# A change to a kernel

A Trainium2 kernel in raw Bass. Each change is traced through the code before it is run; then its result is given, and at the end why.

## The inputs

The reference program's inputs, by name, type and shape:

~~~text
x: float32 [64, 64, 1024]
itok_B_3_7: int32 [64]
itok_B_4_50: int32 [64]
L0_cond_A: float32 [8, 1024, 16]
L0_cond_B: float32 [8, 16, 1024]
L0_ffn_W_base: float32 [1024, 1024]
L0_ffn_b_base: float32 [1024]
L0_ffn_lora_A: float32 [16, 8, 1024]
L0_ffn_lora_B: float32 [16, 1024, 8]
L0_ffn_router_W: float32 [16, 1024]
L0_ffn_router_b: float32 [16]
L0_ffn_domain_prior: float32 [16]
L0_ffn_active: int32 [4]
L1_cond_A: float32 [64, 1024, 16]
L1_cond_B: float32 [64, 16, 1024]
L1_ffn_W: float32 [1024, 1024]
L1_ffn_b: float32 [1024]
L1_ffn_A: float32 [4, 8, 1024]
L1_ffn_Bm: float32 [4, 1024, 8]
L1_ffn_Wr: float32 [4, 1024]
~~~

## The kernel

This version passes the check below. Parts that the changes do not touch are left out, as marked.

~~~python
from contextlib import ExitStack
import concourse.bass as bass
from concourse import mybir
F32 = mybir.dt.float32
F32R = mybir.dt.float32r
BF16 = mybir.dt.bfloat16
I32 = mybir.dt.int32
ALU = mybir.AluOpType
ACT = mybir.ActivationFunctionType
AX = mybir.AxisListType
P = 128
D = 1024
KT = D // P
SEQS = 64
LEN = 64
RANK = 16
GROUP = 8
STEPS = SEQS // GROUP
TOK = GROUP * LEN
HALF = TOK // 2
HSEQ = GROUP // 2
HR_ = HSEQ * RANK
ADAPT0 = 8
EXP = 4
ER = 8
LR = EXP * ER
FC = EXP * (ER + 1)
# ... lines 28 to 30 left out
TT = TOK // P
SLOT = KT * RANK
PACK = KT * (2 * ER + 1) + 2
SLOTS = 2 * CH
WIDE = D + FC
WIDE_PARTS = ((slice(0, 384), 0), (slice(768, WIDE), 1), (slice(384, 768), 2))
F_PART = 1
F_AT = D - 768
QUARTERS = (2, 3, 0, 1)
# ... lines 40 to 47 stand in the diff
        def sb(name, shape, dt=F32):
            return ctx.enter_context(nc.sbuf_tensor(name, shape, dt))
        def split(name, shape):
            return sb(name + "_hi", shape, F32R), sb(name + "_lo", shape, F32R)
        def sem(name):
            return ctx.enter_context(nc.semaphore(name))
# ... lines 54 to 58 left out
        x_second = tuple(nc.alloc_sbuf_tensor_at(f"x_second_{n}", [P, KT, HALF], F32R,
                                                 offset=xraw1_at + i * KT * HALF * 4)
# ... lines 61 to 69 left out
        w1s_at = nc.sbuf_base
        w1s = (w1s_hi, sb("w1s_lo", [P, KT, WIDE], F32R))
        a0_plain = nc.alloc_sbuf_tensor_at("a0_plain", [P, KT, ADAPT0 * RANK], F32, offset=a1s_at)
        w0_plain = nc.alloc_sbuf_tensor_at("w0_plain", [P, KT, WIDE], F32, offset=w1s_hi_at)
# ... lines 74 to 109 stand in the diff
        a0raw = a0_plain[:].rearrange("p k n -> p (k n)")
# ... lines 111 to 117 stand in the diff
        exp1_raw = cm[:, 0:KT * FC].rearrange("p (k c) -> p k c", c=FC)
        ps_p, ps_s, ps_z, ps_h, ps_t = (bank(n) for n in ("ps_p", "ps_s", "ps_z", "ps_h", "ps_t"))
        ps_d = [bank(f"ps_d{i}") for i in range(3)]
        ids_in, ident_in, marks_in, exp0_in, exp1_sem, rows_in, a0_in = (
            sem(n) for n in ("ids_in", "ident_in", "marks_in", "exp0_in", "exp1_in", "rows_in", "a0_in"))
        w0_in = [sem(f"w0_in{i}") for i in range(KT)]
        w1_in = [sem(f"w1_in{i}") for i in range(KT)]
        x_in_sem = [sem(f"x_in{i}") for i in range(CH)]
        x0_in = [sem(f"x0_in{i}") for i in range(CH)]
        gathered = sem("gathered")
        first_gathered = [sem(f"first_gathered{i}") for i in range(2)]
        stored = [sem(f"stored{i}") for i in range(CH)]
        init_done = sem("init_done")
        small_hi, small_lo, rows_hi, rows_lo, w1_hi, w1_lo = (
# ... lines 132 to 145 stand in the diff
        z_sum, q_done, qm_done, c1_done, c1_hi, c1_lo = (
            sem(n) for n in ("z_sum", "q_done", "qm_done", "c1_done", "c1_hi", "c1_lo"))
        d_done, d_out = sem("d_done"), sem("d_out")
# ... lines 149 to 165 left out
        def after_step(eng, signal, count):
            if not (isinstance(count, int) and count == 0):
                eng.wait_ge(signal, count)
        @block.sync
        def _(sp):
# ... lines 171 to 179 left out
            def gather(picks, seqs, signal=gathered):
                for b in seqs:
                    n0, n1 = picks[b]
                    sp.dma_start(b0raw[:, b, :],
                                 b0_tab[bass.ds(n0, 1)].rearrange("a p n -> p (a n)")).then_inc(signal, 16)
                    sp.dma_start(abraw[:, b, :, :].rearrange("p a n -> p (a n)"),
                                 ab1_tab[bass.ds(n1, 1)].rearrange("a p n -> p (a n)")).then_inc(signal, 16)
# ... lines 187 to 225 left out
            for i in range(CH - 1):
                sp.wait_ge(stored[i], 16 * STEPS)
            sp.wait_ge(stored[CH - 1], 16 * (STEPS - 1 + KC))
        @block.tensor
        def _(pe):
            def product(acc, left, right, first=True, final=True):
                (lh, ll), (rh, rl) = left, right
                pe.matmul(acc, lh, rh, start=first, stop=False, skip_group_check=True)
                pe.matmul(acc, lh, rl, start=False, stop=False, skip_group_check=True)
                return pe.matmul(acc, ll, rh, start=False, stop=final, skip_group_check=True)
            def stacked(acc, high, low, right, first=True, final=True):
                n = right.shape[-1]
                pe.matmul(acc, high, right.rearrange("p a n -> p (a n)"), start=first, stop=False,
                          skip_group_check=True)
                return pe.matmul(acc[:, 0:n], low, right[:, 0, :], start=False, stop=final,
                                 skip_group_check=True)
            def part(pair, *index):
                return tuple(t[index] for t in pair)
            ALL = slice(None)
            def wide_product(n, adapters, weights, k):
                cols, at = WIDE_PARTS[n]
                return product(ps_d[at][:, 0:cols.stop - cols.start], part(adapters, ALL, k, ALL),
                               part(weights, ALL, k, cols), k == 0, k == KT - 1)
            def project(g, half):
                first = isinstance(g, int) and g == 0
# ... lines 251 to 254 left out
                for kc in range(CH):
# ... lines 256 to 261 left out
                    for k in range(KC * kc, KC * (kc + 1)):
                        cols = tuple(t[:, k, 2 - 2 * half:4 - 2 * half, :].rearrange("p a n -> p (a n)")
                                     for t in bst)
                        mm = product(ps_p[:, half * HALF:(half + 1) * HALF], cols, part(source, ALL, k, ALL),
                                     k == 0, k == KT - 1)
# ... lines 267 to 273 stand in the diff
            stay_busy(9)
            pe.wait_ge(a0_in, 16)
            for k in range(KT):
# ... lines 277 to 279 left out
            pe.wait_ge(exp0_in, 16 * EXP)
            for k in range(KT):
                mm = plain(ps_d[2][:, 0:FC], a0_plain[:, k, :], exp0_zl[:, :, k, :], k)
            mm.then_inc(m0_done, 1)
            stay_busy(7)
            def turn_m0():
                for banks, m0 in (((ps_s, ps_t), m0s[0]), ((ps_z, ps_h), m0s[1])):
                    for k in range(KT):
                        mm = pe.transpose(banks[k // 4][:, (k % 4) * P:(k % 4 + 1) * P],
                                          m0[:, k * P:(k + 1) * P].bitcast(F32), ident[:])
                    mm.then_inc(m0t_done, 1)
# ... lines 291 to 413 stand in the diff
            def copy(dst, src):
                return act.activation(dst, src, ACT.Copy)
            def split_x(g, par, half, chunks=range(CH)):
                n = 2 * g + half
                for i in chunks:
                    act.wait_ge(x_in_sem[i], 16 * g)
                    act.wait_ge(x_used, CH * n + (i + 1 - CH))
                    copy(xs[0][:, KC * i:KC * (i + 1), :],
                         xraw[par][:, KC * i:KC * (i + 1), half * HALF:(half + 1) * HALF]).then_inc(x_hi, 1)
            def split_b(g, quarters=QUARTERS):
                if not (isinstance(g, int) and g == 0):
                    act.wait_ge(gathered, 16 * 2 * GROUP * g)
                for q in quarters:
                    copy(b_quarter(bst[0], q), b_raw(q)).then_inc(b_hi, 1)
            def split_a(g):
# ... lines 429 to 442 stand in the diff
            act.wait_ge(bias_step, 1)
            act.activation(cb[:, 1, :], cb[:, 0, :], ACT.Ln).then_inc(ln_done, 1)
            act.wait_ge(ln_done, 1)
            act.activation(ex[:, 0, :], cb[:, 1, :], ACT.Exp)
            act.wait_ge(exp1_sem, 32)
            copy(exp1_hi, exp1_raw).then_inc(small_hi, 1)
# ... lines 449 to 456 stand in the diff
                    for n in range(2):
                        copy(m0s[0][:, n * TOK:(n + 1) * TOK], ps_d[n][:]).then_inc(m0_hi, 1)
                    copy(f0s[:, 0, :], ps_d[2][:, 0:FC]).then_inc(m0_hi, 1)
                act.wait_ge(x0_in[i], 16)
# ... lines 461 to 466 stand in the diff
            split_a(0)
            for k in range(KT):
                act.wait_ge(w1_in[k], 16)
                copy(w1s[0][:, k, 0:D], w1raw[k]).then_inc(w1_hi, 1)
                if k == 1:
                    for n, (dst, banks) in enumerate(((hr_hi, (ps_s, ps_t)), (hr_lo, (ps_z, ps_h)))):
                        act.wait_ge(m0t_done, n + 1)
                        for h in range(2):
                            copy(dst[:, 4 * h:4 * h + 4, 0:P], banks[h][:].rearrange("p (k n) -> p k n", n=P)
# ... lines 476 to 487 stand in the diff
                    width = min(cols.stop, D) - cols.start
                    act.wait_ge(m1_done, 3 * g + n + 1)
# ... lines 490 to 515 stand in the diff
                if not last:
                    split_x(g + 1, 1 - par, 0, range(CH) if first else [2, 3])
                wide_high(2)
                if first:
                    split_b(g + 1, QUARTERS[2:4])
                if not last:
                    split_x(g + 1, 1 - par, 1, [0])
                act.wait_ge(c1_done, 2 * g + 1)
                for half in range(2):
# ... lines 525 to 539 stand in the diff
            def low(dst, whole, high):
# ... lines 541 to 553 stand in the diff
                for half in range(2):
# ... lines 555 to 566 stand in the diff
                    dve.wait_ge(b_hi, 4 * g + n + 1)
                    low(b_quarter(bst[1], q), b_raw(q), b_quarter(bst[0], q)).then_inc(b_lo, 1)
            def split_second_x(g, par, chunks):
                for i in chunks:
# ... lines 571 to 580 stand in the diff
                hr_hi[:, :, P:P + LR].rearrange("p k (e r) -> p e k r", e=EXP)).then_inc(small_lo, 1)
            dve.wait_ge(ln_done, 1)
            dve.tensor_tensor(cb[:, 0, :], cb[:, 1, :], exp0_routerb, ALU.add).then_inc(bias_step, 1)
            dve.wait_ge(small_hi, 3)
# ... lines 585 to 597 stand in the diff
                        cols = slice(n * TOK, (n + 1) * TOK)
                        dve.wait_ge(m0_hi, n + 1)
# ... lines 600 to 608 stand in the diff
                        xraw[0][:, KC * i:KC * (i + 1), half * HALF:(half + 1) * HALF],
                        dst[0][:, KC * i:KC * (i + 1), :]).then_inc(x_first_lo, 1)
            split_b(0)
            dve.wait_ge(a_hi, 1)
            low(a1s[1][:].rearrange("p k (b r) -> p b k r", b=GROUP), a_raw,
                a1s[0][:].rearrange("p k (b r) -> p b k r", b=GROUP)).then_inc(a_lo, 1)
            for k in range(KT):
# ... lines 616 to 634 stand in the diff
                    cols, at = WIDE_PARTS[n]
                    width = min(cols.stop, D) - cols.start
# ... lines 637 to 652 stand in the diff
                    dve.tensor_reduce(zs, ps_z[:, 0:TT * 2 * FC].rearrange("p (j a e c) -> p j e c a", j=TT,
                                                                           a=2, e=EXP),
                                      AX.X, ALU.add).then_inc(z_sum, 1)
                    dve.wait_ge(z_sum, 2 * g + layer + 1)
                    logits = zs[:, :, :, ER]
                    if layer == 0:
                        dve.tensor_tensor(lg[:], logits, cb[:, 0:1, :].to_broadcast([P, TT, EXP]), ALU.add
# ... lines 660 to 669 stand in the diff
                    dve.wait_ge(exp_done, 2 * g + layer + 1)
                    dve.tensor_reduce(rs[:, 0, :], ex[:], AX.X, ALU.add).then_inc(sm_step, 1)
                    dve.wait_ge(sm_step, at + 4)
                    dve.reciprocal(rs[:, 1, :], rs[:, 0, :]).then_inc(sm_step, 1)
                    dve.wait_ge(sm_step, at + 5)
                    dve.scalar_tensor_tensor(out=lg[:], in0=ex[:], scalar=2.0,
                                             in1=rs[:, 1, :].rearrange("p (j a) -> p j a", a=1)
# ... lines 677 to 694 stand in the diff
                if first:
                    split_b(g + 1, (0, 1))
# ... lines 697 to 711 stand in the diff
                if not last:
                    split_second_x(g + 1, 1 - par, [0, 1, 2])
                if last:
                    wide_low(2)
                softmax(1)
                if not last:
                    wide_low(2)
# ... lines 719 to 734 stand in the diff
            def low(dst, whole, high):
                return pool.tensor_tensor(dst, whole, high.bitcast(F32), ALU.subtract)
# ... lines 737 to 746 left out
            pool.dma_start(ident[:], identity).then_inc(ident_in, 16)
            pool.wait_ge(ids_in, 16)
            experts = nc.values_load_multi_w_load_instructions(
                ids[0:1, bass.ds(2 * SEQS, EXP)], (mybir.EngineType.Pool,), min_val=0, max_val=15)[1]
            for e, n in enumerate(experts):
                pool.dma_start(exp0_raw[:, e, :], exp0[bass.ds(n, 1)].rearrange("a p n -> p (a n)")
# ... lines 753 to 765 stand in the diff
            def body(g, par, last):
                if not last:
# ... lines 768 to 770 left out
def kernel(x, itok_B_3_7, itok_B_4_50, L0_cond_A, L0_cond_B, L0_ffn_W_base, L0_ffn_b_base, L0_ffn_lora_A,
# ... lines 772 to 784 left out
    rows = np.arange(P)
    seq_of_row, seq_of_col = rows % HR_ // RANK, np.arange(HALF) // LEN
    marks = np.concatenate([
        seq_of_row[:, None] == seq_of_col[None, :],
        np.where(rows[:, None] % RANK == rows[None, :] % RANK, rows[None, :] // RANK, -2),
    ], axis=1).astype(mybir.dt.np(BF16))
# ... lines 791 to 825 left out
~~~

## The check

Each version is built for the chip and then run in the instruction-level simulator with its race detector on. The run must end, and the outputs must be finite and agree with the reference within bounds. A version can fail by a data race, a semaphore race, a deadlock, NaN or inf, wrong values, a read of memory that it has not written, or a refusal by the build. The simulator fills memory that was never written with NaN and refuses most reads of bytes that still belong to an earlier tile.

## Change 1, to the kernel above

~~~diff
--- before.py
+++ after.py
@@ -40,8 +40,7 @@
 EPS = 1e-12
 L1ROWS = (slice(0, HR_), slice(HR_, P))
 L0ROWS = (slice(HR_, P), slice(0, HR_))
-E0ROWS = (slice(HR_, HR_ + LR), slice(0, LR))
-E1ROWS = (slice(HR_ + LR, P), slice(LR, 2 * LR))
+ELO = slice(2 * LR, 3 * LR)
 def two_layer_adapter_lora(nc, x_in, id0_row, all_ids, a0, b0_tab, ab1_tab, w0, w1, exp0, exp0_rows,
                            exp1_in, exp1_rows, bias, identity, marks, out):
     with ExitStack() as ctx:
@@ -74,36 +73,42 @@
         w1_plain = nc.alloc_sbuf_tensor_at("w1_plain", [P, KT, WIDE], F32, offset=w1s_at)
         m0s = split("m0s", [P, D])
         hr = sb("hr", [P, KT, 2, HC], F32R)
-        m1x_hi = sb("m1x_hi", [P, 2, D], F32R)
-        m1x_lo_at = nc.sbuf_base
-        m1x = (m1x_hi, sb("m1x_lo", [P, 2, D], F32R))
-        rows_plain = nc.alloc_sbuf_tensor_at("rows_plain", [P, D], F32, offset=m1x_lo_at)
-        k1 = split("k1", [P, TOK])
-        k2 = split("k2", [P, TOK])
-        c0s = split("c0s", [P, TOK])
+        res_at = nc.sbuf_base
+        res = sb("res", [P, 2, 2, D], F32R)
+        rows_plain = nc.alloc_sbuf_tensor_at("rows_plain", [P, D], F32, offset=res_at)
+        erows = sb("erows", [P, D], F32R)
+        cf_at = nc.sbuf_base
+        cf = sb("cf", [P, 2, TOK], F32R)
+        exp0_plain = nc.alloc_sbuf_tensor_at("exp0_plain", [P, EXP * PACK], F32, offset=cf_at)
+        ce_hi = sb("ce_hi", [P, TOK], F32R)
+        ce_lo = sb("ce_lo", [P, TOK], F32R)
+        cm_at = nc.sbuf_base
         cm = sb("cm", [P, TOK])
-        sel = sb("sel", [P, 2, P], F32R)
+        idi, idf, bia = (nc.alloc_sbuf_tensor_at(n, [P, 2, STEPS], dt, offset=cm_at + (KT * FC + 16 * i) * 4)
+                         for i, (n, dt) in enumerate((("idi", I32), ("idf", F32), ("bia", F32))))
+        pick_at = nc.sbuf_base
+        pick = sb("pick", [P, P], F32R)
+        sel = nc.alloc_sbuf_tensor_at("sel", [P, P], F32, offset=pick_at)
         hsb = sb("hsb", [P, 2, P])
         hb = hsb[:, 1, LR:LR + 1]
-        hts = tuple(t[:, 0:P] for t in c0s)
-        hls = split("hls", [P, 2, P])
+        ht = sb("ht", [P, 2, P], F32R)
+        htx = sb("htx", [P, 2, 2, P], F32R)
+        he = sb("he", [P, P], F32R)
         f0s = sb("f0s", [P, 2, FC], F32R)
+        f0x = sb("f0x", [P, 2, 2, FC], F32R)
         f1s = sb("f1s", [P, 2, 2, FC], F32R)
-        lp = sb("lp", [P, TT * P + HR_])
+        lp = sb("lp", [P, (TT + 1) * HR_])
         lg = sb("lg", [P, TT, EXP])
-        mx = sb("mx", [P, TT])
-        ex = sb("ex", [P, TT, EXP])
         rs = sb("rs", [P, 2, TT])
+        mx, ex = rs[:, 0, :], lg
         ident = sb("ident", [P, P])
-        mark = sb("mark", [P, HALF + P], BF16)
-        mask = mark[:, 0:HALF].rearrange("p (a t) -> p a t", a=1).to_broadcast([P, 2, HALF])
-        adapter_of = mark[:, HALF:]
-        idi = sb("idi", [P, 2, STEPS], I32)
-        idf = sb("idf", [P, 2, STEPS])
+        mark = nc.alloc_sbuf_tensor_at("mark", [P, HALF], BF16, offset=cm_at + (KT * FC + 48) * 4)
+        same_seq = sb("same_seq", [P, HSEQ], BF16)
+        mask = same_seq[:].rearrange("p (b t) -> p b t", t=1).to_broadcast([P, HSEQ, LEN])
+        adapter_of = sb("adapter_of", [P, P], BF16)[:]
         ids = sb("ids", [1, 2 * SEQS + EXP], I32)
-        cb = sb("cb", [P, 2, EXP])
-        bia = sb("bia", [P, 2, KT])
-        bsum = sb("bsum", [P, KT])
+        own_id, bsum = lp[:, TT * HR_:TT * HR_ + STEPS], lp[:, TT * HR_ + STEPS:TT * HR_ + STEPS + KT]
+        cb = lp[:, TT * HR_ + 16:TT * HR_ + 16 + 2 * EXP].rearrange("p (a e) -> p a e", a=2)
         hr_hi, hr_lo = hr[:, :, 0, :], hr[:, :, 1, :]
         exp1_hi, exp1_lo = (w[:, :, D:WIDE] for w in w1s)
         zs = hsb[:].rearrange("p a n -> p (a n)")[:, 0:TT * FC].rearrange("p (j e c) -> p j e c", j=TT, e=EXP)
@@ -111,7 +116,7 @@
         w0raw = [w0_plain[:, k, 0:D] for k in range(KT)]
         rows_raw = rows_plain[:]
         w1raw = [w1_plain[:, k, 0:D] for k in range(KT)]
-        exp0_raw = lp[:, 0:EXP * PACK].rearrange("p (e n) -> p e n", e=EXP)
+        exp0_raw = exp0_plain[:].rearrange("p (e n) -> p e n", e=EXP)
         exp0_zl = exp0_raw[:, :, 0:KT * (ER + 1)].rearrange("p e (k c) -> p e k c", k=KT)
         exp0_cols = exp0_raw[:, :, KT * (ER + 1):PACK - 2].rearrange("p e (k r) -> p e k r", k=KT)
         exp0_routerb, exp0_prior = exp0_raw[:, :, PACK - 2], exp0_raw[:, :, PACK - 1]
@@ -132,14 +137,17 @@
             sem(n) for n in ("small_hi", "small_lo", "rows_hi", "rows_lo", "w1_hi", "w1_lo"))
         m0_done, m0_hi, m0_lo, m0t_done, m0t_copied = (
             sem(n) for n in ("m0_done", "m0_hi", "m0_lo", "m0t_done", "m0t_copied"))
+        sel_turned, pick_ready, f0_picked, f0x_ready, m0_picked, m0x_ready, htx_done, htx_ready = (
+            sem(n) for n in ("sel_turned", "pick_ready", "f0_picked", "f0x_ready", "m0_picked", "m0x_ready",
+                             "htx_done", "htx_ready"))
         x_first_lo = sem("x_first_lo")
         bias_step, ln_done = sem("bias_step"), sem("ln_done")
         x_hi, x_lo, x_lo_dve, x_used = (sem(n) for n in ("x_hi", "x_lo", "x_lo_dve", "x_used"))
         b_hi, b_lo, a_hi, a_lo = (sem(n) for n in ("b_hi", "b_lo", "a_hi", "a_lo"))
-        cm_done, c0_hi, c0_lo, sel_built, sel_done = (
-            sem(n) for n in ("cm_done", "c0_hi", "c0_lo", "sel_built", "sel_done"))
-        k1_hi, k1_lo, h_done, h_sum, h_copied, ht_done, ht_hi, ht_lo = (
-            sem(n) for n in ("k1_hi", "k1_lo", "h_done", "h_sum", "h_copied", "ht_done", "ht_hi", "ht_lo"))
+        cm_done, c0_hi, c0_lo, sel_built = (
+            sem(n) for n in ("cm_done", "c0_hi", "c0_lo", "sel_built"))
+        h_done, h_sum, ht_done, ht_hi, ht_lo = (
+            sem(n) for n in ("h_done", "h_sum", "ht_done", "ht_hi", "ht_lo"))
         m1_done, m1_hi, m1_lo, f1_lo = (sem(n) for n in ("m1_done", "m1_hi", "m1_lo", "f1_lo"))
         z_done, sm_step, exp_done, alpha_done, l_done, t_done, l_hi, l_lo = (
             sem(n) for n in ("z_done", "sm_step", "exp_done", "alpha_done", "l_done", "t_done", "l_hi", "l_lo"))
@@ -267,7 +275,7 @@
                     mm.then_inc(x_used, 1)
             def stay_busy(count):
                 for _ in range(count):
-                    pe.matmul(ps_z[:], k2[0][:, 0:P], k2[1][:], start=True, stop=True, skip_group_check=True)
+                    pe.matmul(ps_z[:], ce_hi[:, 0:P], ce_hi[:], start=True, stop=True, skip_group_check=True)
             def plain(acc, left, right, k):
                 return pe.matmul(acc, left, right, start=k == 0, stop=k == KT - 1, skip_group_check=True)
             pe.wait_ge(init_done, 1)
@@ -291,123 +299,159 @@
             pe.wait_ge(ident_in, 16)
             pe.wait_ge(m0_lo, 2)
             turn_m0()
+            def turn_sel(g, to):
+                pe.wait_ge(sel_built, g + 1)
+                pe.transpose(to, sel[:], ident[:]).then_inc(sel_turned, 1)
+            def pick_f0(g, to):
+                pe.wait_ge(pick_ready, g + 1)
+                pe.matmul(to, pick[:], f0s[:].rearrange("p a n -> p (a n)"), start=True, stop=True,
+                          skip_group_check=True).then_inc(f0_picked, 1)
+            def pick_m0(chunk, to):
+                cols = slice(chunk * HALF, (chunk + 1) * HALF)
+                for n in range(2):
+                    mm = pe.matmul(to[:, n * HALF:(n + 1) * HALF], pick[:], m0s[n][:, cols], start=True,
+                                   stop=True, skip_group_check=True)
+                mm.then_inc(m0_picked, 1)
+            pe.wait_ge(m0_lo, 3)
+            turn_sel(0, ps_d[0][:, 0:P])
+            pick_f0(0, ps_d[1][:, 0:2 * FC])
             project(0, 0)
             project(0, 1)
             pe.wait_ge(m0t_copied, 4)
             pe.wait_ge(small_lo, 3)
             def body(g, par, last):
-                after_step(pe, h_sum, 2 * g)
+                if not (isinstance(g, int) and g == 0):
+                    pe.wait_ge(f0x_ready, 2 * g + 2)
                 for k in range(KT):
                     high, low = (t[:, k, 1:3, :].rearrange("p a n -> p (a n)") for t in bst)
                     mm = stacked(ps_h[:, 0:2 * HC], high, low, hr[:, k, :, :],
                                  k == 0, k == KT - 1)
                 mm.then_inc(h_done, 1)
                 first = isinstance(g, int) and g == 0
-                def selected():
-                    pe.wait_ge(sel_built, 2 * g + 2)
-                    pe.wait_ge(c0_lo, g + 1)
-                    after_step(pe, c1_done, 2 * g)
-                    for half in range(2):
-                        cols = slice(half * HALF, (half + 1) * HALF)
-                        pe.matmul(ps_s[:, cols], sel[:, half, :], c0s[0][:, cols], start=True, stop=False,
-                                  skip_group_check=True)
-                        mm = pe.matmul(ps_s[:, cols], sel[:, half, :], c0s[1][:, cols], start=False, stop=True,
-                                       skip_group_check=True)
-                    mm.then_inc(sel_done, 1)
                 def wide(n, chunks=range(KT)):
                     for k in chunks:
                         mm = wide_product(n, a1s, w1s, k)
                     if k == KT - 1:
                         mm.then_inc(m1_done, 1)
-                def route(layer, coefs, weights):
+                def route(layer, weights):
                     for j in range(TT):
                         if layer == 1 and j % 2 == 0:
                             pe.wait_ge(c1_lo, 2 * g + j // 2 + 1)
-                        high, low = part(coefs, ALL, slice(j * P, (j + 1) * P))
-                        mm = stacked(ps_z[:, j * 2 * FC:(j + 1) * 2 * FC], high, low,
-                                     weights[:, j // 2, :, :] if layer else weights[:])
+                        high, low = (cf[:, n, j * P:(j + 1) * P] for n in range(2))
+                        mm = stacked(ps_z[:, j * 2 * FC:(j + 1) * 2 * FC], high, low, weights[:, j // 2, :, :])
                     mm.then_inc(z_done, 1)
                 def turn():
                     for j in range(TT):
-                        at = j * P + (j // 2) * HR_
-                        mm = pe.transpose(ps_t[:, j * P:(j + 1) * P], lp[:, at:at + P], ident[:])
+                        mm = pe.transpose(ps_t[:, j * P:(j + 1) * P], lp[:, j * HR_:j * HR_ + P], ident[:])
                     mm.then_inc(t_done, 1)
                 pe.wait_ge(a_lo, g + 1)
                 if first:
-                    pe.wait_ge(m0_lo, 3)
+                    pe.wait_ge(f0x_ready, 2)
                     for k in range(KT):
                         pe.wait_ge(w1_lo, k + 1)
                         for n in range(2):
                             mm = wide_product(n, a1s, w1s, k)
                             if k == KT - 1:
                                 mm.then_inc(m1_done, 1)
-                        if k == KT - 2:
-                            selected()
+                        if k in (3, 4):
+                            pick_m0(k - 3, (ps_s, ps_z)[k - 3])
                 else:
-                    selected()
                     after_step(pe, d_out, KT * g)
                     wide(0)
-                pe.wait_ge(h_copied, g + 1)
-                after_step(pe, l_lo, 4 * g)
+                pe.wait_ge(h_sum, 2 * g + 2)
+                if first:
+                    pe.wait_ge(m0x_ready, 4)
+                else:
+                    pe.wait_ge(m0x_ready, 8 * g + 8)
                 pe.transpose(ps_t[:, 0:P], hsb[:, 0, :], ident[:])
                 pe.transpose(ps_t[:, P:2 * P], hsb[:, 1, :], ident[:]).then_inc(ht_done, 1)
-                pe.wait_ge(k1_lo, g + 1)
+                pe.wait_ge(c0_lo, g + 1)
                 after_step(pe, l_done, 2 * g)
-                route(0, k1, f0s)
+                route(0, f0x)
                 if not first:
                     wide(1)
                 wide(2, range(KT // 2))
+                pe.wait_ge(ht_lo, g + 1)
+                for n in range(2):
+                    mm = pe.matmul(ps_h[:, n * P:(n + 1) * P], pick[:], ht[:, n, :], start=True, stop=True,
+                                   skip_group_check=True)
+                mm.then_inc(htx_done, 1)
                 pe.wait_ge(l_done, 2 * g + 1)
-                pe.wait_ge(ht_lo, g + 1)
                 turn()
-                wide(2, range(KT // 2, KT))
-                product(ps_s[:], part(hts, ALL, ALL), part(k1, ALL, ALL), True, False)
-                pe.wait_ge(l_lo, 4 * g + 2)
-                for half in range(2):
-                    cols = slice(half * HALF, (half + 1) * HALF)
-                    mm = product(ps_s[:, cols], part(hls, ALL, half, ALL), part(k2, ALL, cols), False, True)
-                mm.then_inc(q_done, 1)
+                wide(2, range(KT // 2, 3 * KT // 4 if last else KT))
+                def query():
+                    pe.wait_ge(htx_ready, 2 * g + 2)
+                    for half in range(2):
+                        cols = slice(half * HALF, (half + 1) * HALF)
+                        product(ps_s[:, cols], (htx[:, half, 0, :], htx[:, half, 1, :]),
+                                (cf[:, 0, cols], cf[:, 1, cols]), half == 0, False)
+                    pe.wait_ge(l_lo, 2 * g + 1)
+                    pe.wait_ge(l_hi, 4 * g + 2)
+                    pe.matmul(ps_s[:], he[:], ce_hi[:], start=False, stop=False, skip_group_check=True)
+                    pe.matmul(ps_s[:], he[:], ce_lo[:], start=False, stop=True,
+                              skip_group_check=True).then_inc(q_done, 1)
+                query()
+                if last:
+                    wide(2, range(3 * KT // 4, KT))
+                if first:
+                    pick_m0(2, ps_h)
                 banks = result_banks(last)
-                def from_layer0(m):
-                    product(banks[m % len(banks)][:], part(m0s, ALL, slice(m * P, (m + 1) * P)), part(k1, ALL, ALL),
-                            True, False)
+                def from_layers(m):
+                    for half in range(2):
+                        cols = slice(half * HALF, (half + 1) * HALF)
+                        product(banks[m % len(banks)][:, cols],
+                                (res[:, half, 0, m * P:(m + 1) * P], res[:, half, 1, m * P:(m + 1) * P]),
+                                (cf[:, 0, cols], cf[:, 1, cols]), half == 0, False)
                 def start_results(tiles):
                     for m in tiles:
-                        if m < 3:
-                            pe.wait_ge(m1_lo, 6 * g + (4, 4, 6)[m])
-                        from_layer0(m)
-                if last:
-                    start_results((0, 1, 3))
-                else:
+                        pe.wait_ge(m1_lo, 6 * g + (4, 4, 6, 6, 6)[m])
+                        from_layers(m)
+                if not last:
                     project(g + 1, 0)
                 pe.wait_ge(f1_lo, 2 * g + 2)
-                route(1, k2, f1s)
+                route(1, f1s)
+                if first:
+                    pick_m0(3, ps_s)
                 if last:
-                    start_results((4, 2))
+                    start_results((0, 1, 2, 3, 4))
                 else:
                     project(g + 1, 1)
-                if last:
-                    from_layer0(5)
                 pe.wait_ge(l_done, 2 * g + 2)
                 turn()
                 if last:
-                    from_layer0(6)
+                    from_layers(5)
+                    from_layers(6)
                 else:
+                    if first:
+                        pe.wait_ge(m0x_ready, 8)
                     start_results(range(3))
-                pe.wait_ge(l_lo, 4 * g + 4)
+                pe.wait_ge(l_lo, 2 * g + 2)
+                pe.wait_ge(l_hi, 4 * g + 4)
                 for m in range(KT):
-                    if m >= len(banks):
-                        if not last:
-                            pe.wait_ge(d_out, KT * g + (m + 1 - len(banks)))
-                            from_layer0(m)
-                    for half in range(2):
-                        cols = slice(half * HALF, (half + 1) * HALF)
-                        mm = product(banks[m % len(banks)][:, cols], part(m1x, ALL, half, slice(m * P, (m + 1) * P)),
-                                     part(k2, ALL, cols), False, True)
-                    mm.then_inc(d_done, 1)
+                    if m >= len(banks) and not last:
+                        pe.wait_ge(d_out, KT * g + (m + 1 - len(banks)))
+                        from_layers(m)
+                    acc = banks[m % len(banks)]
+                    pe.matmul(acc[:], erows[:, m * P:(m + 1) * P], ce_hi[:], start=False, stop=False,
+                              skip_group_check=True)
+                    pe.matmul(acc[:], erows[:, m * P:(m + 1) * P], ce_lo[:], start=False, stop=True,
+                              skip_group_check=True).then_inc(d_done, 1)
                     if last and m == 3:
                         pe.wait_ge(d_out, KT * g + 1)
-                        from_layer0(KT - 1)
+                        from_layers(KT - 1)
+                    if not last:
+                        if m == 0:
+                            turn_sel(g + 1, ps_h[:, 0:P])
+                        if m == 2:
+                            pick_f0(g + 1, ps_h[:, P:P + 2 * FC])
+                            pick_m0(0, ps_s)
+                        if m == 4:
+                            pick_m0(1, ps_z)
+                        if m == 6:
+                            pe.wait_ge(cm_done, g + 2)
+                            pick_m0(2, ps_p)
+                        if m == 7:
+                            pick_m0(3, ps_t)
             steps(pe, body)
         @block.scalar
         def _(act):
@@ -429,14 +473,24 @@
                 if not (isinstance(g, int) and g == 0):
                     act.wait_ge(gathered, 16 * 2 * GROUP * g)
                 copy(a1s[0][:].rearrange("p k (b r) -> p b k r", b=GROUP), a_raw).then_inc(a_hi, 1)
-            def h_and_k1(g):
-                act.wait_ge(h_sum, 2 * g + 2)
-                copy(hsb[:, 1, HR_:HR_ + LR], hsb[:, 1, 0:LR]).then_inc(h_copied, 1)
-                act.wait_ge(sel_done, g + 1)
-                copy(k1[0][:], ps_s[:]).then_inc(k1_hi, 1)
             def c0_high(g):
                 act.wait_ge(cm_done, g + 1)
-                copy(c0s[0][:], cm[:]).then_inc(c0_hi, 1)
+                after_step(act, d_done, KT * g)
+                copy(cf[:, 0, :], cm[:]).then_inc(c0_hi, 1)
+            def pick_high(g, src):
+                act.wait_ge(sel_turned, g + 1)
+                copy(pick[:], src).then_inc(pick_ready, 1)
+            def f0x_high(g, src):
+                act.wait_ge(f0_picked, g + 1)
+                for half in range(2):
+                    copy(f0x[L0ROWS[half], half, :, :].rearrange("p a n -> p (a n)"), src[L0ROWS[half], :]
+                         ).then_inc(f0x_ready, 1)
+            def m0x_high(g, chunk, src):
+                act.wait_ge(m0_picked, 4 * g + chunk + 1)
+                for half in range(2):
+                    rows = L0ROWS[half]
+                    copy(res[rows, half, :, chunk * HALF:(chunk + 1) * HALF],
+                         src[rows, :].rearrange("p (a n) -> p a n", a=2)).then_inc(m0x_ready, 1)
             act.wait_ge(exp0_in, 16 * EXP)
             copy(hr_hi[:, :, P:P + LR].rearrange("p k (e r) -> p e k r", e=EXP), exp0_cols
                  ).then_inc(small_hi, 1)
@@ -449,8 +503,7 @@
             copy(hr_hi[:, :, P + LR:P + LR + 1], bia[:, 0, :].rearrange("p (k a) -> p k a", a=1)
                  ).then_inc(small_hi, 1)
             act.wait_ge(rows_in, 16 * (EXP + 1))
-            for half in range(2):
-                copy(m1x[0][L0ROWS[half], half, :], rows_raw[L0ROWS[0], :]).then_inc(rows_hi, 1)
+            copy(erows[0:HR_, :], rows_raw[0:HR_, :]).then_inc(rows_hi, 1)
             for i in range(CH):
                 if i == CH - 1:
                     act.wait_ge(m0_done, 1)
@@ -461,6 +514,8 @@
                 for half, dst in enumerate((xs, x_second)):
                     copy(dst[0][:, KC * i:KC * (i + 1), :],
                          xraw[0][:, KC * i:KC * (i + 1), half * HALF:(half + 1) * HALF]).then_inc(x_hi, 1)
+            pick_high(0, ps_d[0][:, 0:P])
+            f0x_high(0, ps_d[1][:, 0:2 * FC])
             for i in range(2):
                 act.wait_ge(first_gathered[i], 16 * GROUP)
                 split_b(0, QUARTERS[2 * i:2 * i + 2])
@@ -476,12 +531,12 @@
                                  ).then_inc(m0t_copied, 1)
                 if k == 4:
                     c0_high(0)
-            h_and_k1(0)
+            for chunk in range(2):
+                m0x_high(0, chunk, (ps_s, ps_z)[chunk])
             def body(g, par, last):
                 first = isinstance(g, int) and g == 0
-                if not first:
-                    h_and_k1(g)
                 if not last and not first:
+                    act.wait_ge(h_done, g + 1)
                     split_b(g + 1)
                 def wide_high(n):
                     cols, at = WIDE_PARTS[n]
@@ -490,26 +545,28 @@
                     for half in range(2):
                         if n == F_PART:
                             copy(f1s[L1ROWS[half], half, 0, :], ps_d[at][L1ROWS[half], F_AT:F_AT + FC])
-                        copy(m1x[0][L1ROWS[half], half, cols.start:cols.start + width],
+                        copy(res[L1ROWS[half], half, 0, cols.start:cols.start + width],
                              ps_d[at][L1ROWS[half], 0:width]).then_inc(m1_hi, 1)
                 def coef_high(layer):
                     act.wait_ge(t_done, 2 * g + layer + 1)
-                    for half in range(2):
-                        rows, cols = (E0ROWS, E1ROWS)[layer][half], slice(half * HALF, (half + 1) * HALF)
-                        copy(k2[0][rows, cols], ps_t[rows, cols]).then_inc(l_hi, 1)
+                    copy(ce_hi[0:HR_, :], ps_t[0:HR_, :]).then_inc(l_hi, 1)
+                    act.wait_ge(l_hi, 4 * g + 2 * layer + 1)
+                    copy(ce_hi[HR_:P, :], ce_hi[0:HR_, :].bitcast(F32)).then_inc(l_hi, 1)
                 def softmax_exp(layer):
                     act.wait_ge(sm_step, 9 * g + 4 * layer + 3)
                     act.activation(ex[:], lg[:], ACT.Exp).then_inc(exp_done, 1)
                 wide_high(0)
                 act.wait_ge(ht_done, g + 1)
-                copy(hts[0][:], ps_t[:, 0:P]).then_inc(ht_hi, 1)
-                for half in range(2):
-                    rows = E0ROWS[half]
-                    copy(hls[0][rows, half, :], ps_t[rows, P:2 * P]).then_inc(ht_hi, 1)
+                copy(ht[:, 0, :], ps_t[:, 0:P]).then_inc(ht_hi, 1)
+                copy(he[0:LR, :], ps_t[0:LR, P:2 * P]).then_inc(ht_hi, 1)
                 if not last and not first:
                     split_x(g + 1, 1 - par, 0, [0, 1])
                 softmax_exp(0)
                 wide_high(1)
+                act.wait_ge(htx_done, g + 1)
+                for half in range(2):
+                    copy(htx[L0ROWS[half], half, :, :].rearrange("p a n -> p (a n)"), ps_h[L0ROWS[half], 0:2 * P]
+                         ).then_inc(htx_ready, 1)
                 coef_high(0)
                 if first:
                     split_b(g + 1, QUARTERS[0:2])
@@ -525,15 +582,24 @@
                     cols = slice(half * HALF, (half + 1) * HALF)
                     if half == 1:
                         act.wait_ge(c1_done, 2 * g + 2)
-                    copy(k2[0][L1ROWS[half], cols], cm[L1ROWS[half], cols]).then_inc(c1_hi, 1)
+                    copy(cf[L1ROWS[half], 0, cols], cm[L1ROWS[half], cols]).then_inc(c1_hi, 1)
+                if first:
+                    m0x_high(0, 2, ps_h)
                 if not last:
                     split_x(g + 1, 1 - par, 1, range(1, CH))
                 softmax_exp(1)
+                if first:
+                    m0x_high(0, 3, ps_s)
                 if not last:
                     split_a(g + 1)
                 coef_high(1)
                 if not last:
+                    pick_high(g + 1, ps_h[:, 0:P])
+                    f0x_high(g + 1, ps_h[:, P:P + 2 * FC])
+                    for chunk, src in enumerate((ps_s, ps_z, ps_p)):
+                        m0x_high(g + 1, chunk, src)
                     c0_high(g + 1)
+                    m0x_high(g + 1, 3, ps_t)
             steps(act, body)
         @block.vector
         def _(dve):
@@ -541,13 +607,15 @@
                 return dve.tensor_tensor(dst, whole, high.bitcast(F32), ALU.subtract)
             def masked(g):
                 dve.wait_ge(x_used, 2 * CH * (g + 1))
-                dve.tensor_tensor(cm[:].rearrange("p (a t) -> p a t", a=2),
-                                  ps_p[:].rearrange("p (a t) -> p a t", a=2), mask, ALU.mult).then_inc(cm_done, 1)
+                for half in range(2):
+                    cols = slice(half * HALF, (half + 1) * HALF)
+                    ins = dve.tensor_tensor(cm[:, cols].rearrange("p (b t) -> p b t", t=LEN),
+                                            ps_p[:, cols].rearrange("p (b t) -> p b t", t=LEN), mask, ALU.mult)
+                ins.then_inc(cm_done, 1)
             def select(g):
-                after_step(dve, sel_done, g)
-                for half in range(2):
-                    dve.tensor_scalar(sel[:, half, :], adapter_of, idf[:, half, bass.ds(g, 1)], None,
-                                      ALU.is_equal).then_inc(sel_built, 1)
+                after_step(dve, htx_done, g)
+                dve.tensor_scalar(sel[:], adapter_of, own_id[:, bass.ds(g, 1)], None, ALU.is_equal
+                                  ).then_inc(sel_built, 1)
             def h_to_sbuf(g):
                 whole = hsb[:].rearrange("p a n -> p (a n)")
                 dve.wait_ge(h_done, g + 1)
@@ -555,12 +623,9 @@
                     dve.tensor_reduce(whole[L1ROWS[half], 0:HC],
                                       ps_h[L1ROWS[1 - half], 0:2 * HC].rearrange("p (a n) -> p n a", a=2),
                                       AX.X, ALU.add).then_inc(h_sum, 1)
-            def k1_low(g):
-                dve.wait_ge(k1_hi, g + 1)
-                low(k1[1][:], ps_s[:], k1[0][:]).then_inc(k1_lo, 1)
             def c0_low(g):
                 dve.wait_ge(c0_hi, g + 1)
-                low(c0s[1][:], cm[:], c0s[0][:]).then_inc(c0_lo, 1)
+                low(cf[:, 1, :], cm[:], cf[:, 0, :]).then_inc(c0_lo, 1)
             def split_b(g, order=range(4)):
                 for n in order:
                     q = QUARTERS[n]
@@ -571,10 +636,12 @@
                     dve.wait_ge(x_hi, 2 * CH * g + CH + i + 1)
                     low(xs[1][:, KC * i:KC * (i + 1), :], xraw[par][:, KC * i:KC * (i + 1), HALF:],
                         xs[0][:, KC * i:KC * (i + 1), :]).then_inc(x_lo_dve, 1)
-            for t in (*hls, f1s, *k2):
+            for t in (ce_hi, ce_lo, he, f0x, f1s, htx):
                 dve.memset(t[:].bitcast(F32), 0.0)
+            dve.memset(lp[:], 0.0)
             dve.memset(hr[:, :, :, HC - 1:HC].bitcast(F32), 0.0)
             dve.memset(hsb[:, 1, :], 0.0).then_inc(init_done, 1)
+            dve.wait_ge(init_done, 1)
             dve.wait_ge(small_hi, 1)
             dve.tensor_scalar(cb[:, 0, :], exp0_prior, EPS, None, ALU.add).then_inc(bias_step, 1)
             low(hr_lo[:, :, P:P + LR].rearrange("p k (e r) -> p e k r", e=EXP), exp0_cols,
@@ -585,13 +652,18 @@
             low(exp1_lo, exp1_raw, exp1_hi).then_inc(small_lo, 1)
             low(hr_lo[:, :, P + LR:P + LR + 1], bia[:, 0, :].rearrange("p (k a) -> p k a", a=1),
                 hr_hi[:, :, P + LR:P + LR + 1]).then_inc(small_lo, 1)
-            dve.tensor_tensor(bsum[:], bia[:, 0, :], bia[:, 1, :], ALU.add).then_inc(bias_step, 1)
-            dve.wait_ge(marks_in, 32)
+            dve.tensor_tensor(bsum, bia[:, 0, :], bia[:, 1, :], ALU.add).then_inc(bias_step, 1)
+            dve.wait_ge(marks_in, 48)
             dve.tensor_copy(idf[:], idi[:]).then_inc(bias_step, 1)
-            for i, half in enumerate((1, 0)):
-                dve.wait_ge(rows_hi, i + 1)
-                low(m1x[1][L0ROWS[half], half, :], rows_raw[L0ROWS[0], :], m1x[0][L0ROWS[0], 0, :]
-                    ).then_inc(rows_lo, 1)
+            dve.wait_ge(bias_step, 4)
+            dve.tensor_tensor(own_id, idf[:, 0, :], idf[:, 1, :], ALU.add).then_inc(bias_step, 1)
+            dve.wait_ge(bias_step, 5)
+            dve.tensor_scalar(own_id, own_id, 1.0, None, ALU.add).then_inc(bias_step, 1)
+            dve.tensor_copy(same_seq[:], mark[:, 0:HALF:LEN]).then_inc(bias_step, 1)
+            dve.wait_ge(rows_hi, 1)
+            low(erows[HR_:P, :], rows_raw[0:HR_, :], erows[0:HR_, :]).then_inc(rows_lo, 1)
+            dve.wait_ge(bias_step, 6)
+            select(0)
             for i in range(CH):
                 if i == CH - 1:
                     for n in range(2):
@@ -600,9 +672,6 @@
                         low(m0s[1][:, cols], ps_d[n][:], m0s[0][:, cols]).then_inc(m0_lo, 1)
                     dve.wait_ge(m0_hi, 3)
                     low(f0s[:, 1, :], ps_d[2][:, 0:FC], f0s[:, 0, :]).then_inc(m0_lo, 1)
-                    dve.wait_ge(small_lo, 3)
-                    dve.wait_ge(bias_step, 4)
-                    dve.memset(lp[:], 0.0).then_inc(init_done, 1)
                 for half, dst in enumerate((xs, x_second)):
                     dve.wait_ge(x_hi, 2 * i + half + 1)
                     low(dst[1][:, KC * i:KC * (i + 1), :],
@@ -616,19 +685,18 @@
                 dve.wait_ge(w1_hi, k + 1)
                 low(w1s[1][:, k, 0:D], w1raw[k], w1s[0][:, k, 0:D]).then_inc(w1_lo, 1)
                 if k == 3:
+                    dve.wait_ge(small_lo, 3)
+                    dve.wait_ge(bias_step, 7)
                     masked(0)
-                    select(0)
                 if k == 4:
                     h_to_sbuf(0)
                 if k == 5:
                     c0_low(0)
-            dve.wait_ge(init_done, 2)
-            k1_low(0)
             def body(g, par, last):
                 first = isinstance(g, int) and g == 0
                 if not first:
+                    c0_low(g)
                     h_to_sbuf(g)
-                    k1_low(g)
                 if not last and not first:
                     split_b(g + 1)
                 def wide_low(n):
@@ -637,16 +705,14 @@
                     to = slice(cols.start, cols.start + width)
                     for half in range(2):
                         dve.wait_ge(m1_hi, 6 * g + 2 * n + half + 1)
-                        low(m1x[1][L1ROWS[half], half, to], ps_d[at][L1ROWS[half], 0:width],
-                            m1x[0][L1ROWS[half], half, to]).then_inc(m1_lo, 1)
                         if n == F_PART:
                             low(f1s[L1ROWS[half], half, 1, :], ps_d[at][L1ROWS[half], F_AT:F_AT + FC],
                                 f1s[L1ROWS[half], half, 0, :]).then_inc(f1_lo, 1)
+                        low(res[L1ROWS[half], half, 1, to], ps_d[at][L1ROWS[half], 0:width],
+                            res[L1ROWS[half], half, 0, to]).then_inc(m1_lo, 1)
                 def coef_low(layer):
-                    for half in range(2):
-                        rows, cols = (E0ROWS, E1ROWS)[layer][half], slice(half * HALF, (half + 1) * HALF)
-                        dve.wait_ge(l_hi, 4 * g + 2 * layer + half + 1)
-                        low(k2[1][rows, cols], ps_t[rows, cols], k2[0][rows, cols]).then_inc(l_lo, 1)
+                    dve.wait_ge(l_hi, 4 * g + 2 * layer + 1)
+                    low(ce_lo[0:HR_, :], ps_t[0:HR_, :], ce_hi[0:HR_, :]).then_inc(l_lo, 1)
                 def softmax(layer):
                     at = 9 * g + (4 if layer else 0)
                     dve.wait_ge(z_done, 2 * g + layer + 1)
@@ -660,10 +726,10 @@
                                           ).then_inc(sm_step, 1)
                         dve.wait_ge(sm_step, at + 1)
                         logits = lg[:]
-                    dve.tensor_reduce(mx[:], logits, AX.X, ALU.max).then_inc(sm_step, 1)
+                    dve.tensor_reduce(mx, logits, AX.X, ALU.max).then_inc(sm_step, 1)
                     dve.wait_ge(sm_step, at + 2)
                     dve.tensor_tensor(lg[:], logits,
-                                      mx[:].rearrange("p (j a) -> p j a", a=1).to_broadcast([P, TT, EXP]),
+                                      mx.rearrange("p (j a) -> p j a", a=1).to_broadcast([P, TT, EXP]),
                                       ALU.subtract).then_inc(sm_step, 1)
                     if layer == 1 and not last:
                         split_second_x(g + 1, 1 - par, [3])
@@ -677,18 +743,15 @@
                                              .to_broadcast([P, TT, EXP]),
                                              op0=ALU.mult, op1=ALU.mult).then_inc(alpha_done, 1)
                     dve.wait_ge(alpha_done, 2 * g + layer + 1)
-                    to = lp[:, HR_:HR_ + TT * P].rearrange("p (j e r) -> p j e r", j=TT, r=ER)[
+                    to = lp[:, 0:TT * HR_].rearrange("p (j e r) -> p j e r", j=TT, r=ER)[
                         :, :, layer * EXP:(layer + 1) * EXP, :]
                     dve.tensor_tensor(to, zs[:, :, :, 0:ER],
                                       lg[:].rearrange("p j (e a) -> p j e a", a=1)
                                       .to_broadcast([P, TT, EXP, ER]), ALU.mult).then_inc(l_done, 1)
                 wide_low(0)
-                dve.wait_ge(ht_hi, 3 * g + 3)
-                low(hts[1][:], ps_t[:, 0:P], hts[0][:])
-                for half in range(2):
-                    rows = E0ROWS[half]
-                    ins = low(hls[1][rows, half, :], ps_t[rows, P:2 * P], hls[0][rows, half, :])
-                ins.then_inc(ht_lo, 1)
+                dve.wait_ge(ht_hi, 2 * g + 2)
+                low(ht[:, 1, :], ps_t[:, 0:P], ht[:, 0, :])
+                low(he[ELO, :], ps_t[0:LR, P:2 * P], he[0:LR, :]).then_inc(ht_lo, 1)
                 softmax(0)
                 wide_low(1)
                 coef_low(0)
@@ -697,15 +760,15 @@
                 dve.wait_ge(q_done, g + 1)
                 for half in range(2):
                     cols = slice(half * HALF, (half + 1) * HALF)
-                    dve.scalar_tensor_tensor(out=ps_s[:, cols], in0=ps_s[:, cols], scalar=hb,
-                                             in1=mark[:, 0:HALF], op0=ALU.add, op1=ALU.mult
+                    query = ps_s[:, cols].rearrange("p (b t) -> p b t", t=LEN)
+                    dve.scalar_tensor_tensor(out=query, in0=query, scalar=hb, in1=mask, op0=ALU.add, op1=ALU.mult
                                              ).then_inc(qm_done, 1)
                     dve.wait_ge(qm_done, 2 * g + half + 1)
                     dve.tensor_tensor(cm[:, cols], cm[:, cols], ps_s[:, cols], ALU.add).then_inc(c1_done, 1)
                 for half in range(2):
                     cols = slice(half * HALF, (half + 1) * HALF)
                     dve.wait_ge(c1_hi, 2 * g + half + 1)
-                    low(k2[1][L1ROWS[half], cols], cm[L1ROWS[half], cols], k2[0][L1ROWS[half], cols]
+                    low(cf[L1ROWS[half], 1, cols], cm[L1ROWS[half], cols], cf[L1ROWS[half], 0, cols]
                         ).then_inc(c1_lo, 1)
                 if first:
                     split_b(g + 1, (2, 3))
@@ -719,16 +782,13 @@
                 coef_low(1)
                 if not last:
                     masked(g + 1)
+                    select(g + 1)
                 banks = result_banks(last)
                 for m in range(KT):
                     dve.wait_ge(d_done, KT * g + m + 1)
                     dve.scalar_tensor_tensor(out=xraw[par][:, m, :], in0=banks[m % len(banks)][:],
                                              scalar=bsum[:, m:m + 1], in1=xraw[par][:, m, :],
                                              op0=ALU.add, op1=ALU.add).then_inc(d_out, 1)
-                    if not last and m == 1:
-                        select(g + 1)
-                    if not last and m == 2:
-                        c0_low(g + 1)
             steps(dve, body)
         @block.gpsimd
         def _(pool):
@@ -753,13 +813,14 @@
                                ).then_inc(exp0_in, 16)
             pool.dma_start(exp1_raw.rearrange("p k c -> p (k c)"), exp1_in).then_inc(exp1_sem, 16)
             pool.dma_start(bia[:], bias).then_inc(exp1_sem, 16)
-            pool.dma_start(mark[:], marks).then_inc(marks_in, 16)
+            pool.dma_start(mark[:], marks[:, 0:HALF]).then_inc(marks_in, 16)
+            pool.dma_start(adapter_of, marks[:, HALF:]).then_inc(marks_in, 16)
             pool.dma_start(idi[:], id0_row).then_inc(marks_in, 16)
             for e, n in enumerate(experts):
-                r0 = E0ROWS[0].start + e * ER
+                r0 = e * ER
                 pool.dma_start(rows_raw[r0:r0 + ER, :],
                                exp0_rows[bass.ds(n, 1)].rearrange("a r o -> (a r) o")).then_inc(rows_in, 16)
-            pool.dma_start(rows_raw[E1ROWS[0], :], exp1_rows).then_inc(rows_in, 16)
+            pool.dma_start(rows_raw[LR:2 * LR, :], exp1_rows).then_inc(rows_in, 16)
             for i in range(CH):
                 pool.dma_start(xraw[0][:, KC * i:KC * (i + 1), :], x_in[0, :, KC * i:KC * (i + 1), :]
                                ).then_inc(x0_in[i], 16)
~~~

### Trace

1. Hunks in order.
- Constants: E0ROWS and E1ROWS go, ELO = 64:96 comes.
- SBUF: `m1x`, `k1`, `k2`, `c0s`, `hls` go. `res`, `erows`, `cf`, `ce_hi`, `ce_lo`, `pick`, `ht`, `htx`, `he`, `f0x` come. Overlays: `rows_plain` on `res`, `exp0_plain` on `cf`, `idi/idf/bia/mark` on `cm`, `sel` on `pick`, `own_id/bsum/cb` in `lp`, `mx/ex` in `rs/lg`.
- Semaphores: eight new; `sel_done`, `k1_*`, `h_copied` go.
- PE: `turn_sel`, `pick_f0`, `pick_m0`, new query and results.
- ACT: `pick_high`, `f0x_high`, `m0x_high`, new `coef_high`, `c0_high`.
- DVE: masks by `same_seq`, one `select`, earlier init, `c0_low` moved.
- Pool: marks load in two DMAs (48 in all).

2. Overlay sizes. PACK = 8*17+2 = 138, so `exp0_plain` is 552 words inside `cf`'s 1024. On `cm`, `exp1_raw` takes words 0:288, idi 288, idf 304, bia 320, `mark` 336:464, under 512. In `lp` (320 words), own_id is 256:264, bsum 264:272, cb 272:280. The buffers removed sum to about as much as those added, so no space question.

3. Are overlay contents dead when overwritten? `masked(0)` writes `cm` after `dve.wait_ge(small_lo, 3)` and `bias_step, 7`; the seventh increment is the `same_seq` copy, and the ACT reads of bia and exp1_raw lie under `small_hi, 3`, already awaited. `c0_high(0)` writes `cf` after cm_done 1, which follows x_used, hence PE's `exp0_zl` products. `rows_raw` is last read by the `erows` low, ahead of `select(0)` on DVE; `m0x_high(0,0)` comes after sel_built, sel_turned, pick_ready and m0_picked. All three are ordered.

4. Init chain. The `lp` memset now precedes `cb`, with `dve.wait_ge(init_done, 1)` between. bias_step runs 1 prior, 2 routerb, 3 bsum, 4 idf, 5 sum, 6 plus one, 7 same_seq; waits 4, 5 and 6 stand before the dependent same-engine reads, which the Trainium skill's Vector page requires. The plus-one form needs -1 in the row's other half; the host line is left out. The -2 filler in `adapter_of` is consistent with that.

5. Is the selection transposed the right way? sel[r,c] is one where c = 16*id + r%16. `pick` = its transpose, so `matmul(to, pick, m0s)` gives row r = m0s[c]. The picked hi and lo pass through unchanged by a factor of one. `f0x` and `htx` fill L0ROWS[half] and stay zero elsewhere from the memset. `res` gets L0ROWS from `m0x_high`, L1ROWS from `wide_high/low`; the halves are complementary and four 256-column chunks cover 1024. No unwritten byte is left in it.

6. Expert terms. `he` rows 0:32 high, 64:96 low; `ce_hi` rows 64:128 duplicate 0:64; `ce_lo` 64:128 is zero. Thus he·ce_hi + he·ce_lo = hh + lh + hl. `erows` likewise with 64 rows. In `turn`, `lp[:, j*64:j*64+128]` at j = 3 reads own_id, bsum, cb and zeros, but lands in output rows 64:128, while only `ps_t[0:HR_]` is used. Values agree.

7. PSUM flags. Query: half 0 starts, which clears the bank's bits; half 1 with start=False then overwrites, as the PSUM page states; `he` adds on both. `from_layers` is the same. `pick_m0` starts twice in one bank, but neither group accumulates afterwards, so the second clear costs nothing.

8. `sel` overlays `pick`: can `select(g+1)` overwrite a pick still in use? It waits `htx_done` g+1. In body 0, `pick_m0(2)` and `pick_m0(3)` come after htx, a real concern. But `masked(1)` precedes `select(1)` and waits x_used 4*CH, raised by `project(1,1)`, issued after `pick_m0(3)` on PE; the TensorE page says matmuls complete in program order. For g >= 1 all picks of g precede htx of g. Closed by `dve.wait_ge(x_used, 2 * CH * (g + 1))`.

9. `res` rewritten while results run. Chunk 0 (columns 0:256, m = 0,1) is picked at m = 2; chunk 1 (m = 2,3) at m = 4; chunk 2 (m = 4,5) at m = 6; chunk 3 (m = 6,7) at m = 7, after `from_layers(7)`. `m0x_high` waits m0_picked, so each write follows the last read.

10. Banks, end of body g. ps_h: sel transpose, ACT copy, then `pick_f0` waits pick_ready; the next body's h waits f0x_ready 2g+2. ps_s is free after c1_lo, ps_z after l_done 2g+2, ps_p by `cm_done, g + 2`, ps_t by l_lo 2g+2. The next ps_t transposes wait m0x_ready 8g+8 (two per chunk, four chunks). In body 0 four are awaited early, and 8 before `start_results` and `turn_sel`. Initially ps_d[0] and ps_d[1] are released by m0_lo 3 and then f0x_ready 2.

11. ACT against DVE on one bank. `coef_low` waits the first l_hi; ACT's second copy reads SBUF. wide halves use rows 0:64 and 64:128, different quadrants. F1's low read now precedes m1_lo, so `from_layers(1)` follows it. ps_t for `ht` and `he`: ACT first, then DVE at ht_hi 2g+2, then `turn` after ht_lo. `result_banks` is left out; start_results(range(3)) with `m >= len(banks)` implies three banks for a middle trip. For the last trip, starts are no earlier than before relative to route and turn.

12. `cf` and `cm`. `c0_high(g+1)` waits d_done 8(g+1), after every read of `cf`. c1 goes to L1ROWS after c1_done, itself after q_done; `route(1)` waits c1_lo. `c0_low` reads `cm` at the next body's start, before any new write to it on DVE.

13. Softmax aliases: ex = lg in place under sm_step and exp_done; mx is read before `rs[:,0]` is summed. zs covers hsb words 0:144; hb is word 160, untouched.

14. Deadlock, trip 0 and a middle trip. PE m = 0 waits sel_built g+2: DVE select precedes its result loop. PE m = 2 waits pick_ready: ACT reaches `pick_high` after `coef_high(1)`, whose t_done is already raised. PE m = 6 needs cm_done, done earlier. ACT `c0_high` needs d_done of m = 7, then chunk 3, picked at m = 7. At the last trip, query needs htx_ready, which needs wide_high(1) only; the rest of wide(2) follows. In body 0 ACT's chunk 2 waits a pick issued after query. No cycle appears.

15. Operand legality: the two SBUF inputs of `low(erows[HR_:P])` both start at partition 0; `he` low has one PSUM and one SBUF input. `mask` is a stepped-zero 3-D read beside 3-D outputs.

16. Weighing: no fault was found. The riskiest new access is `select(g+1)` writing over `pick`, closed by the x_used wait in `masked`. Residual doubt lies in left-out host ids and bank lists. The forecast is that the version passes.

Verdict before the run: it passes the check (chance of passing: 77 in 100).

### Result

The version passed the check. It also gave the right result on a Trainium2 chip.

## Why change 1 passed

A near version failed with a data race:

~~~text
PsumBankConflict: PSUM bank conflict (core 0): PE WRITE(ps_h) and the earlier Activation READ(ps_h) both use PSUM bank 3, partitions 0-31, and nothing orders them: the earlier instruction is Activation instruction #82 and engine PE is only synchronized with Activation instructions through #80.
Prior Instruction I-3139 : ACT Activation out=[dt.float32r@f0x_set+72:[[144, 64], [1, 72]]] in=[dt.float32@ps_h_set+128:[[512, 64], [1, 72]], 0, 1, 0] func=ActivationFunctionType.Copy  update:S[f0x_ready]++1
[cut]
~~~

From that version to this one:

~~~diff
--- before.py
+++ after.py
@@ -321,5 +321,6 @@
             pe.wait_ge(small_lo, 3)
             def body(g, par, last):
-                after_step(pe, h_sum, 2 * g)
+                if not (isinstance(g, int) and g == 0):
+                    pe.wait_ge(f0x_ready, 2 * g + 2)
                 for k in range(KT):
                     high, low = (t[:, k, 1:3, :].rearrange("p a n -> p (a n)") for t in bst)
@@ -366,5 +367,4 @@
                 pe.transpose(ps_t[:, P:2 * P], hsb[:, 1, :], ident[:]).then_inc(ht_done, 1)
                 pe.wait_ge(c0_lo, g + 1)
-                pe.wait_ge(f0x_ready, 2 * g + 2)
                 after_step(pe, l_done, 2 * g)
                 route(0, f0x)
@@ -537,4 +537,5 @@
                 first = isinstance(g, int) and g == 0
                 if not last and not first:
+                    act.wait_ge(h_done, g + 1)
                     split_b(g + 1)
                 def wide_high(n):
~~~

The easiest place to break is `ps_h` between trips. Near the end of body g, PE runs `pick_f0(g + 1, ps_h[:, P:P + 2 * FC])`, ACT copies it out in `f0x_high` with two increments of `f0x_ready`, and the next trip's h product rewrites the bank.

In the near version that product waited only for `h_sum, 2 * g`; `f0x_ready, 2 * g + 2` stood just before `route(0, f0x)`. The message names ACT's read of `ps_h` by instruction #82, whose output at `f0x_set+72` over 64 partitions is the second copy, half 1. PE was synchronized only through #80, likely the copy in `pick_high`. The message does not name the PE instruction, but in the printed code the h product is PE's only write to `ps_h` between `pick_f0(g + 1, ...)` and the place where the near version waited for `f0x_ready`.

Now each later trip waits `f0x_ready, 2 * g + 2` before h, so both copies are finished. The old `h_sum` wait is covered by `pe.wait_ge(h_sum, 2 * g + 2)` inside the previous body.

The rule is the skill's on PSUM: two engines on one bank and quadrant must be ordered by a semaphore.

A second line, `act.wait_ge(h_done, g + 1)` before `split_b(g + 1)`, keeps ACT from rewriting `bst` while h reads it. The removed `h_and_k1` had given that through `h_sum`. The version without this wait alone was not run.

The trace in hindsight. Step 10 decided it, naming the `f0x_ready` wait ahead of the next h. Step 14 is false in "which needs wide_high(1) only": ACT also passes `ht_done`, `softmax_exp(0)` and `htx_done` before those copies. No cycle follows, since the PE work behind each of them is issued before the query.

The trace never traced `bst` after `h_and_k1` was removed, so the `h_done` wait went unnamed, and step 16 ranked `pick` above `ps_h`. Step 4 rested on unprinted host ids, and steps 10 and 11 on the left-out `result_banks`; the simulator pass and the right chip result settle those doubts for this input.

To carry over. When a PSUM bank is given a new use at the end of a trip, check that the next trip's first write to it waits for the new reader, not only the old one. When a helper is removed, check what its waits protected, as `h_and_k1` did for `bst`.
